# A change to a kernel

A Trainium2 kernel in raw Bass. Each change is traced through the code before it is run; then its result is given, and at the end why.

## The inputs

From the reference program:

~~~python
kernel_name = 'mk_gnn_ffn_d1_gnn_r8_d37eb0'
~~~

The reference program's inputs, by name, type and shape:

~~~text
x: float32 [6250, 256]
src: int32 [100000]
dst: int32 [100000]
L0_gnn_W1: float32 [512, 256]
L0_gnn_g1: float32 [512]
L0_gnn_b1: float32 [512]
L0_gnn_W2: float32 [256, 512]
L0_gnn_g2: float32 [256]
L0_gnn_b2: float32 [256]
L0_ffn_W1: float32 [256, 1024]
L0_ffn_b1: float32 [1024]
L0_ffn_Wg: float32 [1024, 8]
L0_ffn_bg: float32 [8]
L0_ffn_Wd: float32 [8, 1024, 256]
L0_ffn_bd: float32 [8, 256]
~~~

## The kernel

This version passes the check below. Parts that the changes do not touch are left out, as marked.

~~~python
from contextlib import ExitStack
import concourse.bass as bass
from concourse import mybir
F32, F16, I32, F32R = mybir.dt.float32, mybir.dt.float16, mybir.dt.int32, mybir.dt.float32r
I16, U8 = mybir.dt.int16, mybir.dt.uint8
ACT = mybir.ActivationFunctionType
ALU = mybir.AluOpType
AX = mybir.AxisListType
P = 128
N, C, IC, HID, NEXP, NE = 6250, 256, 512, 1024, 8, 100000
EPS = 1e-5
NT = -(-N // P)
NP_ = NT * P
LAST = N - (NT - 1) * P
KC, KI, KH = C // P, IC // P, HID // P
# ... lines 16 to 59 left out
def gnn_ffn_kernel(nc, x, src, dst, w1t, g1, b1, w2t, g2, b2, fw1, fb1, fwg, fbg, fwd, fbd, out, upto=99):
    with ExitStack() as ctx:
# ... lines 62 to 80 left out
        m.at = at
# ... lines 82 to 99 left out
        take = Place(m, R5)
# ... lines 101 to 106 left out
        m.id16 = small("id16", [P], F16)
# ... lines 108 to 143 left out
        m.ps = ctx.enter_context(nc.psum_tensor("ps", [P, 8, 512], F32))
# ... lines 145 to 148 left out
        m.xn_dram = nc.dram_tensor("xn_dram", [NP_, 2 * C], F16, kind="Internal").ap()
        m.w1_dram = nc.dram_tensor("w1_dram", [W1ITEMS, P, 2 * 512], F16, kind="Internal").ap()
        m.wd_dram = nc.dram_tensor("wd_dram", [WDITEMS, P, 2 * 512], F16, kind="Internal").ap()
# ... lines 152 to 154 left out
        m.sorted_h = nc.dram_tensor("sorted_h", [NEXP * REG + P, HID], F32, kind="Internal").ap()
# ... lines 156 to 172 left out
        m.gw = gate_weights(m)
# ... lines 174 to 196 left out
        last = dve.scalar_tensor_tensor(y, t, 1.5, y, ALU.add, ALU.mult)
# ... lines 198 to 202 left out
def prepare(nc, m, a):
# ... lines 204 to 212 left out
    at = lambda name, off, shape, dt: m.at(name, off, shape, dt)
# ... lines 214 to 218 left out
    take = Place(m, m.r3 + 37632)
# ... lines 220 to 224 left out
    take = Place(m, m.work)
# ... lines 226 to 228 left out
    tri, ones16, hist = take("tri", [P, P], F16), take("ones16", [P, P], F16), take("hist", [P, NT], F16)
# ... lines 230 to 243 left out
    S = m.short_sem
    s_pad, s_dst, s_src, s_low, s_words, s_packed, s_rows, s_kept = (S("a_" + n) for n in ("pad", "dst", "src", "low", "words", "packed", "rows", "kept"))
    s_const, s_oh, s_hist, s_histS, s_cnt, s_nrow = (S("a_" + n) for n in ("const", "oh", "hist", "histS", "cnt", "nrow"))
# ... lines 247 to 260 left out
    def sync(sp):
# ... lines 262 to 277 left out
        with nc.allow_non_contiguous_dma("batch norm's parameters to partitions"):
            for to, par in ((m.bn_g1, a.g1), (m.bn_b1, a.b1), (m.bn_g2, a.g2), (m.bn_b2, a.b2)):
                sp.dma_start(to[:, :], par.rearrange("(f p) -> p f", p=P)).then_inc(s_par, 16)
# ... lines 281 to 318 left out
    def gpsimd(pool):
        pool.iota(m.iota_r[:, :], [[1, P]], base=0, channel_multiplier=0, allow_small_or_imprecise_dtypes=True).then_inc(s_const, 1)
        pool.iota(m.iota_k[:, :], [[1, KEYS + 1]], base=0, channel_multiplier=0, allow_small_or_imprecise_dtypes=True).then_inc(s_const, 1)
        pool.memset(tri[:, :], 1.0).then_inc(s_const, 1)
# ... lines 323 to 377 left out
    def tensor(pe):
        pe.wait_ge(s_oh, 3)
# ... lines 380 to 386 left out
        pe.matmul(m.ps[:, 5, 0:NT], tri[:, :], hist[:, :], start=False, stop=True).then_inc(s_cnt, 1)
# ... lines 388 to 427 left out
    def vector(dve):
        link = chain_on(m, dve)
# ... lines 430 to 442 left out
        dve.scalar_tensor_tensor(half_words[:, :, 0], src_i[:, :], 2.0, low_i[:, :], ALU.mult, ALU.subtract).then_inc(s_words, 1)
        dve.wait_ge(s_const, 2)
        wide = lambda k, n: head_f[:, k, :].unsqueeze(2).to_broadcast([HP, NH, n])
        dve.tensor_tensor(oh_l[:, :, :], wide(0, P), m.iota_r[:HP, :].unsqueeze(1).to_broadcast([HP, NH, P]), ALU.is_equal).then_inc(s_oh, 1)
        high = m.iota_k[:HP, 0:NT].unsqueeze(1).to_broadcast([HP, NH, NT])
        dve.tensor_tensor(oh_h[:, :, :], wide(1, NT), high, ALU.is_equal).then_inc(s_oh, 1)
        dve.tensor_tensor(below[:, :, :], wide(1, NT), high, ALU.is_lt).then_inc(s_oh, 1)
# ... lines 450 to 506 left out
        dve.sem_inc(s_first, 1)
# ... lines 508 to 519 left out
        dve.sem_inc(s_col, 1)
# ... lines 521 to 525 left out
        for i in range(NT):
            if i == LISTS:
# ... lines 528 to 531 left out
                dve.sem_inc(s_lsp, 1)
# ... lines 533 to 536 left out
            dve.scalar_tensor_tensor(m.table1[:, i, C:], m.x[:, i, :], scale[:, i:i + 1], m.table1[:, i, :C],
                                     ALU.mult, ALU.subtract).then_inc(s_lo, 1)
# ... lines 539 to 547 left out
def store_table(sp, m, table, t0, t1, s_out):
    sp.dma_start(m.table_dram[t0 * P:t1 * P, :].rearrange("(t p) c -> p t c", p=P), table[:, t0:t1, :]).then_inc(s_out, 16)
# ... lines 550 to 564 left out
    order, at, extra = [], [], list(range(NBUILT, NG))
# ... lines 566 to 587 left out
def aggregate_tensors(m):
    a = Names()
    take = Place(m, m.work)
# ... lines 591 to 593 left out
    take = Place(m, x_at)
# ... lines 595 to 599 left out
    a.at, a.at_i, a.blk_i = take("x_at", [P, 1], F32), take("x_at_i", [1, 1], I32), take("x_blk_i", [1, 1], I32)
# ... lines 601 to 609 left out
    S = m.sem
    a.s_oh, a.s_build, a.s_adj = S("agg_oh"), S("agg_build"), S("agg_adj")
# ... lines 612 to 621 left out
def convert(m, a, args):
# ... lines 623 to 633 left out
    def load(sp, n):
# ... lines 635 to 640 left out
        if what == "abs":
            k, q = divmod(i, NEXP // 2)
            from_, to = args.fwd[2 * q:2 * q + 2, k * P:(k + 1) * P, :].rearrange("e p c -> p e c"), raw(n).rearrange("p (e c) -> p e c", c=C)
        elif what == "x":
            if i < XITEMS - 1:
                from_, to = args.x[2 * i * P:2 * (i + 1) * P, :].rearrange("(t p) c -> p t c", p=P), raw(n).rearrange("p (t c) -> p t c", c=C)
            else:
                sp.wait_ge(a.s_zero, 2)
                from_, to = args.x[(NT - 1) * P:N, :], raw(n)[:LAST, 0:C]
        elif what == "w1":
            k, half = divmod(i, 2)
            from_, to = args.fw1[k * P:(k + 1) * P, half * 512:(half + 1) * 512], raw(n)
        else:
            e, k = divmod(i, KH // 2)
            from_, to = args.fwd[e, 2 * k * P:2 * (k + 1) * P, :].rearrange("(t p) c -> p t c", p=P), raw(n).rearrange("p (t c) -> p t c", c=C)
        sp.dma_start(to, from_).then_inc(a.s_raw[n % RAWR], 16)
    def store(sp, n):
# ... lines 658 to 661 left out
        if what == "x":
            k = min(2, NT - 2 * i)
            to = m.xn_dram[2 * i * P:(2 * i + k) * P, :].rearrange("(t p) c -> p t c", p=P)
            from_ = parts(n)[:, 0:512 * k].rearrange("p (t c) -> p t c", c=512)
        else:
            to, from_ = (m.w1_dram if what == "w1" else m.wd_dram)[i, :, :], parts(n)
        sp.dma_start(to, from_).then_inc(a.s_put[(n - NABS) % PARTR], 16)
# ... lines 669 to 697 left out
    def low(dve, n):
# ... lines 699 to 713 left out
        if what == "x" and i == XITEMS - 1 - RAWR:
# ... lines 715 to 719 left out
            dve.sem_inc(a.s_cvlo, 1)
# ... lines 721 to 725 left out
def one_hots(dve, m, n):
# ... lines 727 to 734 left out
        last = dve.tensor_scalar(a.oh_k[:, n % OHR, i, :], m.iota_k[:, :], m.keyrem[:, 0, j, w:w + 1], None, ALU.is_equal)
    last.then_inc(a.s_oh, 1)
def build_group(pe, m, n):
    a, g = m.agg, n % GPB
    pe.wait_ge(a.s_oh, n + 1)
    if n >= 3:
        pe.wait_ge(a.s_adj, n - 2)
    at = 0
    for i in range(2):
        keys = window(2 * g + i)[2] * NT
        last = pe.matmul(m.ps[:, n % 3, at:at + keys], a.oh_r[:, n % OHR, i, :], a.oh_k[:, n % OHR, i, 0:keys],
                         start=True, stop=True)
# ... lines 747 to 758 left out
def self_loops(dve, m, q, piece):
    a = m.agg
    d0, d1, last = PIECES[piece]
    dve.wait_ge(a.s_adj, GPB * q + last + 1)
    diag = m.adj[:, q % 3, d0:d1, ORDER[q]]
    dve.tensor_tensor(diag, diag, m.id16[:, d0:d1], ALU.add).then_inc(a.s_loop, 1)
# ... lines 765 to 773 left out
def aggregate(nc, m, args, second, table, agg, dis, lead=None):
# ... lines 775 to 793 left out
    def again(eng, before, each, after=None):
# ... lines 795 to 806 left out
    def gather_one_hots(dve, n):
        if bat0 + n >= GOR:
            dve.wait_ge(a.s_gused, bat0 + n - GOR + 1)
        g, part = divmod(n, PT)
# ... lines 811 to 861 left out
    def v_again(dve):
        def before():
            def link(ins):
                ins.then_inc(a.x_init, 1)
                before.n += 1
                dve.wait_ge(a.x_init, before.n)
# ... lines 868 to 875 left out
            link(dve.tensor_tensor(a.cnt[:, :], m.bstart[:, 1:NT + 1], m.bstart[:, 0:NT], ALU.subtract))
# ... lines 877 to 881 left out
            for k in range(6):
                of, to, by = a.end[:, k % 2, :], a.end[:, 1 - k % 2, :], 1 << k
                dve.tensor_copy(to[:, 0:by], of[:, 0:by]).then_inc(a.x_end, 1)
                link(dve.tensor_tensor(to[:, by:NT], of[:, by:NT], of[:, 0:NT - by], ALU.add))
                dve.wait_ge(a.x_end, 6 * second + k + 1)
            link(dve.tensor_tensor(a.first[:, :], a.end[:, 0, :], a.cnt[:, :], ALU.subtract))
            link(dve.scalar_tensor_tensor(a.first[:, :], a.first[:, :], -float(XT * P), m.bstart[:, 0:NT], ALU.mult, ALU.add))
            link(dve.tensor_copy(a.sel[:, :], a.first[:, :]))
        def each(it):
            def link(ins, n):
                ins.then_inc(a.x_chain, 1)
                dve.wait_ge(a.x_chain, it * CHAIN + n)
# ... lines 894 to 903 left out
            link(dve.tensor_scalar(a.idl[:, :], m.id16[:, :], a.own[:, 0:1], None, ALU.mult), 11)
# ... lines 905 to 909 left out
            dve.sem_inc(a.x_at, 1)
            b = dve.value_load(a.blk_i[0:1, 0:1], min_val=0, max_val=NT - 1)
            dve.wait_ge(a.x_idx, it * 32 + 32)
            link(dve.tensor_scalar(a.loc[:, :], a.dst[:, :], a.base[:, 0:1], None, ALU.subtract), 17)
# ... lines 914 to 919 left out
            dve.sem_inc(a.x_tmp, 1)
# ... lines 921 to 928 left out
    def gather_batch(pe, n):
        g, part = divmod(n, PT)
        acc = m.ps[:, 5 + g % 2, :]
        if part == 0:
            if gb0 + g >= 2:
                pe.wait_ge(a.s_gev, gb0 + g - 1)
            pe.matmul(acc, m.id16[:, :], table[:, g, :], start=True, stop=False)
# ... lines 936 to 941 left out
    def turn_dense(pe, b):
        pe.wait_ge(a.s_dev, blk0 + b + 1)
        done = gb0 + sum(len(finished(i)) for i in range(b))
# ... lines 945 to 957 left out
    def t_main(pe):
        for i in range(nd + 1):
# ... lines 960 to 971 left out
            for c in range(NT):
# ... lines 973 to 985 left out
                if i < nd:
                    last = pe.matmul(acc, adj[:, :, c], table[:, c, :], start=c == 0, stop=c == NT - 1)
# ... lines 988 to 991 left out
    def t_again(pe):
        def each(it):
            pe.wait_ge(a.x_at, it + 1)
            pe.sem_inc(a.x_seen, 1)
# ... lines 996 to 998 left out
            pe.matmul(m.ps[:, 3, :], a.idl[:, :], table[:, bass.ds(b, 1), :].rearrange("p a c -> p (a c)"), start=True, stop=False)
# ... lines 1000 to 1038 left out
    def p_main(pool):
# ... lines 1040 to 1042 left out
        for n in range(nbat):
            g, part = divmod(n, PT)
# ... lines 1045 to 1050 left out
    def p_again(pool):
        def each(it):
            pool.wait_ge(a.x_idx, it * 32 + 32)
            pool.sem_inc(a.x_seen, 1)
# ... lines 1055 to 1087 left out
    def s_again(sp):
        def each(it):
            sp.wait_ge(a.x_at, it + 1)
            sp.sem_inc(a.x_seen, 1)
            at = sp.value_load(a.at_i[0:1, 0:1], min_val=0, max_val=NE)
            for to, pad in ((a.src, m.src_pad), (a.dst, m.dst_pad)):
                sp.dma_start(to[:, :], pad[bass.ds(at, XT * P)].rearrange("(p j) -> p j", j=XT)).then_inc(a.x_idx, 16)
# ... lines 1095 to 1126 left out
    def link(ins):
        m.chained += 1
        ins.then_inc(m.s_chain, 1)
        dve.wait_ge(m.s_chain, m.chained)
    return link
def linear(nc, m, a):
    take = Place(m, m.work)
# ... lines 1134 to 1140 left out
    take = Place(m, m.r4)
# ... lines 1142 to 1145 left out
    S = m.middle_sem
# ... lines 1147 to 1175 left out
    with nc.Block(no_gpsimd_drain=True) as block:
# ... lines 1177 to 1187 left out
        def _(pool):
# ... lines 1189 to 1192 left out
            pool.tensor_tensor(w2_lo[:, :, :], raw2[:, :, :], w2_hi[:, :, :].bitcast(F32), ALU.subtract).then_inc(s_w2lo, 1)
# ... lines 1194 to 1197 left out
            pool.tensor_tensor(rs[:, :], ve[:, :], mh[:, :], ALU.pow).then_inc(s_rs, 1)
# ... lines 1199 to 1207 left out
        def _(dve):
# ... lines 1209 to 1211 left out
            def w_low(q):
                f0, f1 = HALVES[q]
                dve.wait_ge(s_whi, q + 1)
                dve.tensor_tensor(w_lo[:, :, f0:f1], raw[:, :, f0:f1], w_hi[:, :, f0:f1].bitcast(F32), ALU.subtract).then_inc(s_wlo, 1)
            def low(s, par):
                dve.wait_ge(s_uhi, s + 1)
                dve.tensor_tensor(u_lo[:, par, :, :], m.agg1[:, :, cols1(s)], u_hi[:, par, :, :].bitcast(F32),
                                  ALU.subtract).then_inc(s_ulo, 1)
# ... lines 1220 to 1224 left out
            def step1(s, par, n):
                if n is None or n + 1 < NSB:
                    low(s + 1, 1 - par)
# ... lines 1228 to 1246 left out
            dve.tensor_tensor(m.aff_b1[:, :], m.bn_b1[:, :], tmp[:, :], ALU.subtract).then_inc(s_aff, 1)
# ... lines 1248 to 1253 left out
            dve.sem_inc(s_tlo, 4)
            def split(i, q, n):
# ... lines 1256 to 1258 left out
                dve.tensor_tensor(four(h_lo, q), h_all[:, :, :, bass.ds(i * P, P)], four(h_hi, q).bitcast(F32), ALU.subtract).then_inc(s_split, 1)
            def table_low(i, bank):
                dve.wait_ge(s_thi, i + 1)
                dve.scalar_tensor_tensor(m.table2[:, bass.ds(i, 1), C:].rearrange("p a c -> p (a c)"), m.ps[:, bank, 0:C],
                                         m.dis2[:, bass.ds(i, 1)], m.table2[:, bass.ds(i, 1), :C].rearrange("p a c -> p (a c)"),
                                         ALU.mult, ALU.subtract).then_inc(s_tlo, 1)
# ... lines 1265 to 1273 left out
        def _(act):
            act.sem_inc(s_h, 4)
# ... lines 1276 to 1279 left out
            def high(s, par):
                act.wait_ge(s_mm, 2 * s + 2)
                act.activation(u_hi[:, par, :, :], m.agg1[:, :, cols1(s)], ACT.Copy).then_inc(s_uhi, 1)
            def evacuate(s, par):
                for q in range(2):
                    act.wait_ge(s_mm, 2 * s + (q + 1 + 4))
                    act.activation(h_of[q][:, :, cols1(s)], m.ps[:, 4 * par + 2 * q:4 * par + 2 * q + 2, 0:SB], ACT.Copy).then_inc(s_h, 1)
            def step1(s, par, n):
                if n is None or n + 1 < NSB:
                    high(s + 1, 1 - par)
# ... lines 1290 to 1292 left out
                if n is None or n >= 1:
                    evacuate(s - 1, 1 - par)
# ... lines 1295 to 1304 left out
            def table_high(i, bank):
                act.wait_ge(s_mm2, i + (1 + 2))
                act.activation(m.table2[:, bass.ds(i, 1), :C].rearrange("p a c -> p (a c)"), m.ps[:, bank, 0:C], ACT.Copy,
# ... lines 1308 to 1321 left out
        def _(pe):
            pe.sem_inc(s_mm, 4)
            pe.wait_ge(s_wlo, 1)
            def step1(s, par, n):
                pe.wait_ge(s_ulo, s + 1)
                for q in range(2):
# ... lines 1328 to 1330 left out
                    for f in (2 * q, 2 * q + 1):
                        for t, (w, u) in enumerate(((w_hi, u_hi), (w_lo, u_hi), (w_hi, u_lo))):
                            for k in range(KC):
                                last = pe.matmul(m.ps[:, 4 * par + f, 0:SB], w[:, k, f * P:(f + 1) * P], u[:, par, k, :],
# ... lines 1335 to 1345 left out
            pe.sem_inc(s_mm2, 2)
# ... lines 1347 to 1356 left out
def finish_gnn(nc, m, a):
# ... lines 1358 to 1360 left out
    xnr = m.at("xn_ring", m.ring_at + RT * C * 4, [P, RT, 2 * C], F16)
    take = Place(m, m.work)
# ... lines 1363 to 1367 left out
    S = m.sem
    s_ve, s_mh, s_rs, s_aff, s_v, s_sum = (S("g_" + n) for n in ("ve", "mh", "rs", "aff", "v", "sum"))
    s_h, s_x1, s_ve3, s_rs3, s_shift3, s_wg = (S("g_" + n) for n in ("h", "x1", "ve3", "rs3", "shift3", "wg"))
# ... lines 1371 to 1374 left out
    gw = m.gw
    m.s_normed = S("g_normed")
    assert take.next <= m.work + 6144
    def sync(sp):
# ... lines 1379 to 1388 left out
        for q in range(len(groups) - RG):
            sp.wait_ge(s_x1, done[q])
            load(q + RG)
            if q == 3:
                sp.dma_start(gw.wg_raw[:, :, :], a.fwg.rearrange("(k p) e -> p k e", p=P)).then_inc(gw.s_par, 16)
                sp.dma_start(gw.bg[:, :], bass.AP(a.fbg.tensor, 0, [[0, P], [1, NEXP]])).then_inc(gw.s_par, 16)
        sp.dma_start(m.w1[:, :, :, :].rearrange("p n h c -> p n (h c)"), m.w1_dram.rearrange("n p f -> p n f")).then_inc(gw.s_w1, 16)
        sp.wait_ge(s_h, len(pairs))
    def gpsimd(pool, beside):
# ... lines 1398 to 1400 left out
        pool.tensor_tensor(rs2[:, :], ve2[:, :], mh[:, :KC], ALU.pow).then_inc(s_rs, 1)
        for q, (t0, k) in enumerate(groups):
            t = slice(t0, t0 + k)
            pool.wait_ge(s_ve3, q + 1)
            pool.tensor_tensor(rs3[:, t], ve3[:, t], mh[:, t], ALU.pow).then_inc(s_rs3, 1)
            if q in beside:
                beside[q]()
    def vector(dve, beside):
        link = chain_on(m, dve)
# ... lines 1410 to 1413 left out
        dve.scalar_tensor_tensor(ve2[:, :], e2[:, 0:1].to_broadcast([P, KC]), EPS, mv2[:, :, 1], ALU.mult, ALU.add).then_inc(s_ve, 1)
# ... lines 1415 to 1417 left out
        dve.tensor_tensor(b2[:, :], m.bn_b2[:, :], tmp[:, :], ALU.subtract).then_inc(s_aff, 1)
# ... lines 1419 to 1426 left out
        def stats(g):
# ... lines 1428 to 1430 left out
            for i in range(t0, t0 + k):
                dve.bn_stats(st3[:, i, :], m.rows[:, i, 0:C]).then_inc(s_sum, 1)
            if t0 + k == sum(groups[q]):
                first, n = groups[q]
                t = slice(first, first + n)
                dve.wait_ge(s_sum, first + n)
                for i in range(first, first + n):
                    last = dve.bn_aggr(mv3[:, i, :], st3[:, i, :])
                link(last)
                dve.tensor_scalar(ve3[:, t], mv3[:, t, 1], XSCALE ** -2, EPS * XSCALE ** -2, ALU.mult, ALU.add).then_inc(s_ve3, 1)
# ... lines 1441 to 1448 stand in the diff
            dve.wait_ge(s_rs3, q + 1)
            dve.scalar_tensor_tensor(shift3[:, t], mv3[:, t, 0], -1.0, rs3[:, t], ALU.mult, ALU.mult).then_inc(s_shift3, 1)
        for g in range(len(pairs) + 1):
            if g < len(pairs):
# ... lines 1453 to 1487 left out
    def tensor(pe, beside):
        for g, (t0, k) in enumerate(pairs):
# ... lines 1490 to 1495 left out
            for i in range(k):
                acc = m.ps[:, g % 4, i * C:(i + 1) * C]
                for n in range(2):
                    pe.matmul(acc, m.id16[:, :], xnr[:, (t0 + i) % RT, n * C:(n + 1) * C], start=n == 0, stop=False)
                for h in range(KC):
                    last = pe.matmul(acc[:, h * P:(h + 1) * P], m.agg2[:, h, (t0 + i) * P:(t0 + i + 1) * P], m.id32[:, :],
                                     start=False, stop=h == KC - 1)
# ... lines 1503 to 1509 stand in the diff
    lead.sync, lead.gpsimd, lead.vector, lead.scalar, lead.tensor = sync, gpsimd, vector, scalar, tensor
    return lead
def ffn_bounds(m, a):
    raw = m.at("w1f_abs", m.r1 + 20480, [P, KC, HID], F32)
    take = Place(m, m.r1 + 28672)
    wg_abs, babs = take("wg_abs", [P, KH, NEXP], F32), take("babs", [P, KH], F32)
    S = m.short_sem
    s_w1, s_b1, s_wabs, s_bp = (S("h_" + n) for n in ("w1", "b1", "wabs", "bp"))
    def on_sync(nc, sp):
        sp.dma_start(raw[:, :, :], a.fw1.rearrange("(k p) h -> p k h", p=P)).then_inc(s_w1, 16)
        with nc.allow_non_contiguous_dma("the bias of the hidden units to partitions"):
# ... lines 1521 to 1529 left out
        link = chain_on(m, dve)
# ... lines 1531 to 1541 left out
def ffn_powers(m):
# ... lines 1543 to 1552 left out
    def on_vector(dve, stage):
        link = chain_on(m, dve)
# ... lines 1555 to 1572 left out
        else:
# ... lines 1574 to 1579 left out
            inverse(inv[:, :], m.alpha[:, :])
            link(dve.tensor_scalar(m.beta[:, :], inv[:, :], low[:, 0:1], None, ALU.mult))
            dve.sem_inc(m.s_powers, 1)
    return turn, spread, on_vector
def ffn(nc, m, a, lead):
# ... lines 1585 to 1591 stand in the diff
REG = 6400
MAXT = 56
assert MAXT * P >= N + NEXP * (P - 1) - P + 1 and REG >= NP_ + P
RW = C + 4
NQ = -(-NT // QT)
NPAIR = -(-NT // 2)
CHUNKS = NQ * KH
# ... lines 1599 to 1605 stand in the diff
    return g
def gate(nc, m, a, lead):
    rows = m.rows
    wg, bg = m.gw.wg, m.gw.bg
    take = Place(m, m.gw.next)
# ... lines 1611 to 1616 stand in the diff
    oh, ohf = take("oh", [P, 2, QT, NEXP], F16), take("ohf", [P, 2, QT, NEXP], F32)
    rk, slotf, slot = take("rk", [P, QT, NEXP], F32), take("slotf", [P, QT], F32), take("slot", [P, NT], I32)
    valid, aside = take("valid", [P, 1], F32), take("aside", [P, 1], F32)
    prow = take("prow", [P, RW], F32)
    tv, count_i, count = take("tv", [64, 1], F32), take("count_i", [64, NEXP], I32), take("count", [64, NEXP], F32)
    sums = take("sums", [64, 2, 4 + NEXP], F32)
    limit, after, mine = take("limit", [64, NEXP], F32), take("after", [64, NEXP], F32), take("mine", [64, NEXP], F32)
    before, most, table = take("before", [64, 1], F32), take("most", [64, 1], F32), take("table", [64, 2], F32)
# ... lines 1625 to 1629 left out
    take = Place(m, m.ff_at + 8192)
    xt_hi, xt_lo = take("q_xt_hi", [P, 2, KC, QT * P], F16), take("q_xt_lo", [P, 2, KC, QT * P], F16)
    hf = take("q_hf", [P, HFR, QT * P], F32)
    h_hi, h_lo = take("q_h16_hi", [P, HRING, QT * P], F16), take("q_h16_lo", [P, HRING, QT * P], F16)
    turned = [take(f"turned{n}", [P, QT, 4, KH, 32], F32) for n in range(2)]
    assert take.next <= m.r5 + 9120
    turned.append(m.at("turned2", m.rows_at, [P, QT, 4, KH, 32], F32))
    LENT = 16
    part_of = lambda i: (i >= 4) + (i >= 6)
    in_part = lambda k: sum(min(QT, NT - QT * i) for i in range(NQ) if part_of(i) == k)
    assert LENT * RW * 4 >= 4 * QT * HID
    buffer_of = [0, 1, 0, 1, 0, 2, 1, 0, 2, 1, 0, 2, 1]
    S = m.sem
    s_tr, s_xthi, s_xt, s_up, s_gelu, s_ahigh, s_phigh, s_low, s_mix = (S("q_" + n) for n in (
        "tr", "xthi", "xt", "up", "gelu", "ahigh", "phigh", "low", "mix"))
# ... lines 1645 to 1660 stand in the diff
                      prow[:, 0:C].unsqueeze(1).to_broadcast([P, HID // C, C])).then_inc(s_padded, 16)
        eng.dma_start(m.sorted_rows[at, :], prow[:, :]).then_inc(s_padded, 16)
    def pair_cols(p):
# ... lines 1664 to 1675 stand in the diff
            eng.wait_ge(s_hscat[buffer_of[i]], 16 * QT * len(held))
        elif buffer_of[i] == 2:
            eng.wait_ge(s_scat[0], 16 * LENT)
    def turned_views(c):
# ... lines 1680 to 1686 stand in the diff
        def _(sp):
            lead.sync(sp)
            sp.wait_ge(s_const, 8)
            for e in range(NEXP + 1):
                blank(sp, slice(e * REG, e * REG + P))
# ... lines 1692 to 1698 left out
            for n in range(3):
                sp.wait_ge(s_hscat[n], 16 * sum(tiles(i) for i in range(NQ) if buffer_of[i] == n))
# ... lines 1701 to 1703 left out
        def _(pool):
            pool.iota(rows[:, :, C].bitcast(I32), [[P, NT]], base=0, channel_multiplier=1).then_inc(s_const, 1)
            pool.memset(tri[:, :], 1.0).then_inc(s_init, 1)
            pool.memset(prow[:, :], 0.0).then_inc(s_init, 1)
            pool.memset(valid[:, :], 1.0).then_inc(s_init, 1)
            pool.memset(sums[:, :, :], 0.0).then_inc(s_init, 1)
            pool.wait_ge(s_init, 4)
            pool.affine_select(out=tri[:, :], in_=tri[:, :], compare_op=ALU.is_ge, fill=0.0,
# ... lines 1712 to 1716 left out
            for t in (run, m.reg_base):
# ... lines 1718 to 1727 left out
            def high(c):
                i, h = divmod(c, KH)
                wide = tiles(i) * P
                pool.wait_ge(s_gelu, c + 1)
                if c >= HRING:
                    pool.wait_ge(s_mix, c - HRING + 1)
                pool.tensor_scalar(h_hi[:, c % HRING, 0:wide], hf[:, c % HFR, 0:wide], m.beta[:, h:h + 1], None, ALU.mult).then_inc(s_phigh, 1)
            def scatter_turned(i):
                pool.wait_ge(s_slot, i + 1)
                for j in range(tiles(i)):
                    pool.indirect_dma_start(m.sorted_h, bass.IndirectOffsetOnAxis(ap=slot[:, QT * i + j:QT * i + j + 1], axis=0),
                                            turned[buffer_of[i]][:, j, :, :, :].rearrange("p b k w -> p (b k w)"), None).then_inc(s_hscat[buffer_of[i]], 16)
            def scatter_rows(i, some=slice(None)):
                pool.wait_ge(s_prob, i + 1)
                for j in range(tiles(i))[some]:
                    t = QT * i + j
                    pool.indirect_dma_start(m.sorted_rows, bass.IndirectOffsetOnAxis(ap=slot[:, t:t + 1], axis=0),
                                            rows[:, t, :], None).then_inc(s_scat[part_of(i)], 16)
            lead.gpsimd(pool, {})
            for i in range(NQ + 1):
# ... lines 1748 to 1750 left out
                if i == 1:
                    pool.wait_ge(s_padded, 32 * (NEXP + 1))
# ... lines 1753 to 1758 left out
            for n in range(3):
                pool.wait_ge(s_hscat[n], 16 * sum(tiles(i) for i in range(NQ) if buffer_of[i] == n))
                pool.wait_ge(s_scat[n], 16 * in_part(n))
            x_gpsimd(pool)
        @block.tensor
        def _(pe):
            def transpose(p):
# ... lines 1766 to 1772 stand in the diff
                                            rows[:, 2 * p + j, k * P:(k + 1) * P], m.id32[:, :])
                last.then_inc(s_tr, 1)
            def hidden(c):
                i, h = divmod(c, KH)
                wide = tiles(i) * P
                if h == 0:
                    pe.wait_ge(s_xt, min(2 * i + 2, NPAIR))
                if c >= UB:
                    pe.wait_ge(s_gelu, c - UB + 1)
                half, at = divmod(h * P, 512)
                for q, (w, x) in enumerate(((0, xt_hi), (1, xt_hi), (0, xt_lo))):
                    for k in range(KC):
                        last = pe.matmul(m.ps[:, c % UB, 0:wide], m.w1[:, 2 * k + half, w, at:at + P], x[:, i % 2, k, 0:wide],
                                         start=q == 0 and k == 0, stop=q == 2 and k == KC - 1)
                last.then_inc(s_up, 1)
            def turn_and_logits(c):
                i, h = divmod(c, KH)
# ... lines 1790 to 1804 stand in the diff
                pe.wait_ge(s_oh, i + 1)
# ... lines 1806 to 1816 stand in the diff
            pe.wait_ge(s_const, 9)
            for c in range(CHUNKS + 6):
                i, h = divmod(c, KH)
                if c < CHUNKS:
# ... lines 1821 to 1823 left out
                if LATER <= c < CHUNKS + LATER:
# ... lines 1825 to 1827 left out
            pe.wait_ge(s_table, 1)
            for k in range(2):
                last = pe.transpose(m.ps[0:1, XB, 64 * k:64 * k + 64], table[:, k:k + 1], m.id32[0:64, 0:64])
            last.then_inc(s_tableT, 1)
            pe.wait_ge(s_table, 2)
            pe.matmul(m.ps[:, XB, 0:64], m.ones[0:64, :], spread[:, :], start=True, stop=True).then_inc(s_tableT, 1)
            x_tensor(pe)
        @block.scalar
        def _(act):
# ... lines 1837 to 1841 left out
            def gelu(c):
                i, h = divmod(c, KH)
                wide = tiles(i) * P
# ... lines 1845 to 1847 left out
                act.activation(hf[:, c % HFR, 0:wide], m.ps[:, c % UB, 0:wide], ACT.Gelu, bias=m.b1f[:, h:h + 1],
                               scale=m.unscale[:, 0:1]).then_inc(s_gelu, 1)
            def high(c):
                i, h = divmod(c, KH)
                wide = tiles(i) * P
# ... lines 1853 to 1855 left out
                if c >= HRING:
                    act.wait_ge(s_mix, c - HRING + 1)
                act.activation(h_hi[:, c % HRING, 0:wide], hf[:, c % HFR, 0:wide], ACT.Copy, scale=m.beta[:, h:h + 1]).then_inc(s_ahigh, 1)
            def keep_turned(c):
# ... lines 1860 to 1866 stand in the diff
                n = tiles(i)
                act.wait_ge(s_now, i + 1)
                if i >= 1:
                    act.wait_ge(s_prob, i)
                act.activation(powers[:, 0:n, :], now[:, 0:n, :], ACT.Tanh, scale=0.5).then_inc(s_pow, 1)
# ... lines 1872 to 1875 left out
            for c in range(CHUNKS + KH):
                i, h = divmod(c, KH)
                if c < CHUNKS:
                    gelu(c)
                if 1 <= c <= CHUNKS:
# ... lines 1881 to 1885 left out
                if LATER <= c < CHUNKS + LATER:
# ... lines 1887 to 1891 left out
        def _(dve):
            link = chain_on(m, dve)
            link(dve.memset(ones16[:, :], 1.0))
            def spare_slots():
                link(dve.tensor_scalar(aside[:, :], lane[:, :], float(NEXP * REG), None, ALU.add))
                link(dve.tensor_tensor(slotf[:, 0:1], aside[:, :], valid[:, :], ALU.mult))
                link(dve.tensor_tensor(aside[:, :], aside[:, :], slotf[:, 0:1], ALU.subtract))
            def xt_low(p):
                dve.wait_ge(s_xthi, p + 1)
                dve.tensor_tensor(xt_lo[pair_cols(p)], pair_bank(p), xt_hi[pair_cols(p)], ALU.subtract).then_inc(s_xt, 1)
            def low(c):
                i, h = divmod(c, KH)
                wide = tiles(i) * P
# ... lines 1905 to 1908 left out
                if c >= HRING:
                    dve.wait_ge(s_mix, c - HRING + 1)
                dve.scalar_tensor_tensor(h_lo[:, c % HRING, 0:wide], hf[:, c % HFR, 0:wide], m.beta[:, h:h + 1], h_hi[:, c % HRING, 0:wide],
                                         ALU.mult, ALU.subtract).then_inc(s_low, 1)
            def keep_turned(c):
                if c % KH in ACT_TURNED:
                    return
                room_turned(dve, c // KH)
# ... lines 1917 to 1938 stand in the diff
                lk(dve.tensor_tensor(ohf[:, par, t, :], sc[:, t, :], best[:, t].unsqueeze(2).to_broadcast([P, n, NEXP]), ALU.is_equal), 7)
                if n == 1:
                    link(dve.tensor_scalar(ohf[:, par, 0, :], ohf[:, par, 0, :], valid[:, 0:1], None, ALU.mult))
                dve.tensor_copy(oh[:, par, t, :], ohf[:, par, t, :]).then_inc(s_oh, 1)
            def place(i):
                n, par = tiles(i), i % 2
                t = slice(0, n)
                def lk(ins, k):
# ... lines 1947 to 1956 stand in the diff
                dve.tensor_copy(slot[:, QT * i:QT * i + n], slotf[:, t]).then_inc(s_slot, 1)
            def probability(i):
                n = tiles(i)
                t = slice(0, n)
                dve.wait_ge(s_pow, i + 1)
# ... lines 1962 to 1966 left out
                dve.tensor_scalar(rows[:, QT * i:QT * i + n, C + 3], total[:, t], m.inv_g[:, 0:1], None, ALU.mult).then_inc(s_prob, 1)
            def tile_table(beside):
                ends = slice(4, 4 + NEXP)
                every = slice(0, 64)
                link(dve.scalar_tensor_tensor(count_i[:, :], run[every, :], float(P - 1), m.reg_base[every, :], ALU.add, ALU.subtract))
                dve.scalar_tensor_tensor(limit[:, :], run[every, :], -float(P), m.reg_base[every, :], ALU.add, ALU.subtract)
# ... lines 1973 to 1981 left out
                link(dve.tensor_scalar(after[:, :], sums[:, 0, ends], tv[:, 0:1], None, ALU.is_le, ALU.add, accum_out=table[:, 1:2]))
                dve.tensor_scalar(limit[:, :], limit[:, :], 0.0, None, ALU.max)
                link(dve.tensor_tensor(after[:, :], after[:, :], count[:, :], ALU.mult))
                dve.tensor_scalar(mine[:, :], m.iota_k[every, 0:NEXP], table[:, 1:2], None, ALU.is_equal)
# ... lines 1986 to 1988 left out
                link(dve.tensor_tensor(before[:, :], tv[:, :], before[:, :], ALU.subtract))
                link(dve.tensor_scalar(within[:, :], before[:, :], float(P), most[:, 0:1], ALU.mult, ALU.min))
                link(dve.scalar_tensor_tensor(table[:, 0:1], table[:, 1:2], float(REG), within[:, :], ALU.mult, ALU.add))
                dve.tensor_scalar(table[:, 1:2], table[:, 1:2], float(NEXP - 1), None, ALU.min).then_inc(s_table, 1)
                dve.wait_ge(s_tableT, 1)
                dve.tensor_copy(m.tile_tab[0:1, :, :].rearrange("p a t -> p (a t)"), m.ps[0:1, XB, 0:128]).then_inc(m.s_tab, 1)
                link(dve.scalar_tensor_tensor(twice[:, :], before[:, :], float(P), within[:, :], ALU.mult, ALU.subtract))
                dve.tensor_scalar(spread[:, :], m.id32[every, 0:64], twice[:, 0:1], None, ALU.mult).then_inc(s_table, 1)
                beside()
                dve.wait_ge(s_tableT, 2)
                dve.tensor_scalar(m.again[:, :], m.ps[:, XB, 0:64], lane[:, 0:1], float(NP_), ALU.is_gt, ALU.mult).then_inc(m.s_again, 1)
            def bias_parts():
# ... lines 2001 to 2005 left out
                link(dve.scalar_tensor_tensor(bd_parts[lower, :], bd[lower, :], g_up[lower, 0:1], bd_parts[lower, :].bitcast(F32),
                                              ALU.mult, ALU.subtract))
                dve.wait_ge(s_scat[1], 16 * 2 * QT)
                dve.tensor_tensor(m.bd_rows[:, :, :], bd_parts[:, :].bitcast(F32).unsqueeze(1).to_broadcast([64, NEXP, C]),
                                  own[:, :].unsqueeze(2).to_broadcast([64, NEXP, C]), ALU.mult).then_inc(m.s_bdp, 1)
# ... lines 2011 to 2013 left out
                    xt_low(p)
            lead.vector(dve, {22: first})
            dve.wait_ge(s_const, 9)
            spare_slots()
# ... lines 2018 to 2023 stand in the diff
                    xt_low(2 * i + 3)
                if h == 7 and 2 * i + 4 < NPAIR:
                    xt_low(2 * i + 4)
                if 2 <= c < CHUNKS + 2:
                    keep_turned(c - 2)
                if h == 1 and 0 <= i - 1 < NQ:
                    choose(i - 1)
                if h == 3 and 0 <= i - 1 < NQ:
                    place(i - 1)
                if c == 8 * KH + 5:
                    bias_parts()
                if h == 6 and 0 <= i - 1 < NQ - 1:
# ... lines 2036 to 2042 left out
def experts(nc, m, a):
    back = m.at("back", m.rows_at, [P, HB, 4, KH, 32], F32)
    assert 4 * HB * HID <= 16 * RW * 4
    take = Place(m, m.rows_at + 24 * RW * 4)
# ... lines 2047 to 2050 left out
    take = Place(m, m.ff_at + 8192)
    kept = take("kept", [P, BODY, HID], F32)
    h_hi, h_lo = take("h16_hi", [P, HB, KH, P], F16), take("h16_lo", [P, HB, KH, P], F16)
    assert take.next <= m.r5 + 9120
    S = m.sem
# ... lines 2056 to 2069 left out
    def sync(sp):
        for i in range(MAXT):
# ... lines 2072 to 2075 left out
            from_ = m.sorted_h[bass.ds(at, P), :].rearrange("(b t) (h w) -> h t b w", t=32, h=4)
            for h in range(4):
                sp.dma_start(kept[32 * h:32 * h + 32, q, :].rearrange("p (b w) -> p b w", b=4), from_[h]).then_inc(s_kept[q], 16)
    def gpsimd(pool):
        pool.sem_inc(s_out, HB)
        pool.sem_inc(s_used, BODY)
        pool.wait_ge(m.s_again, 1)
        for i in range(MAXT):
            q = i % BODY
            pool.wait_ge(s_row[q], 16 * (i // BODY + 1))
            if i >= HB:
                pool.wait_ge(s_st[q % HB], 16 * (i // HB))
                pool.sem_inc(s_used, 1)
# ... lines 2089 to 2097 left out
    def tensor(pe):
        pe.sem_inc(s_down, HB)
# ... lines 2100 to 2114 left out
    def scalar(act):
        act.sem_inc(s_part, HB)
# ... lines 2117 to 2140 left out
    def vector(dve):
        dve.sem_inc(s_low, HB)
# ... lines 2143 to 2146 left out
        def step(i, q, k, n):
# ... lines 2148 to 2151 left out
            dve.tensor_tensor(h_lo[:, q % HB, :, :].rearrange("p k (b w) -> p k b w", b=4), by_chunk(back[:, q % HB, :, :, :]),
                              h_hi[:, q % HB, :, :].rearrange("p k (b w) -> p k b w", b=4), ALU.subtract).then_inc(s_low, 1)
# ... lines 2154 to 2178 left out
~~~

## The check

Each version is built for the chip and then run in the instruction-level simulator with its race detector on. The run must end, and the outputs must be finite and agree with the reference within bounds. A version can fail by a data race, a semaphore race, a deadlock, NaN or inf, wrong values, a read of memory that it has not written, or a refusal by the build. The simulator fills memory that was never written with NaN and refuses most reads of bytes that still belong to an earlier tile.

## Change 1, to the kernel above

~~~diff
--- before.py
+++ after.py
@@ -1441,8 +1441,9 @@
         def logit_weights():
             dve.wait_ge(gw.s_par, 32)
             link(dve.tensor_tensor(gw.wg_raw[:, :, :], gw.wg_raw[:, :, :], m.alpha[:, :].unsqueeze(2).to_broadcast([P, KH, NEXP]), ALU.mult))
-            link(dve.tensor_copy(gw.wg[:, :, 0:NEXP], gw.wg_raw[:, :, :]))
-            dve.tensor_tensor(gw.wg[:, :, NEXP:], gw.wg_raw[:, :, :], gw.wg[:, :, 0:NEXP], ALU.subtract).then_inc(s_wg, 1)
+            dve.tensor_copy(gw.wg[:, :, 0:P], m.id16[:, :].unsqueeze(1).to_broadcast([P, KH, P])).then_inc(s_wg, 1)
+            link(dve.tensor_copy(gw.wg[:, :, P:P + NEXP], gw.wg_raw[:, :, :]))
+            dve.tensor_tensor(gw.wg[:, :, P + NEXP:], gw.wg_raw[:, :, :], gw.wg[:, :, P:P + NEXP], ALU.subtract).then_inc(s_wg, 1)
         def shifts(q):
             first, n = groups[q]
             t = slice(first, first + n)
@@ -1503,7 +1504,7 @@
             last.then_inc(s_h, 1)
             if g in beside:
                 beside[g]()
-        pe.wait_ge(s_wg, 1)
+        pe.wait_ge(s_wg, 2)
         pe.wait_ge(gw.s_w1, 16)
         pe.wait_ge(s_x1, len(pairs))
     lead = Names()
@@ -1585,7 +1586,7 @@
     m.wd = m.at("wd", m.wd_at, [P, NEXP, KH // 2, 2, 2, C], F16)
     gate(nc, m, a, lead)
 QT, HFR, HRING = 4, 4, 6
-UB = 3
+UB = 2
 LATER = 3
 POOL_HIGH = (3,)
 ACT_TURNED = (1, 3, 5, 7)
@@ -1599,7 +1600,7 @@
 def gate_weights(m):
     g = Names()
     take = Place(m, m.work + 6144)
-    g.wg_raw, g.wg = take("wg_raw", [P, KH, NEXP], F32), take("wg", [P, KH, 2 * NEXP], F16)
+    g.wg_raw, g.wg = take("wg_raw", [P, KH, NEXP], F32), take("wg", [P, KH, P + 2 * NEXP], F16)
     g.bg = take("bgB", [P, NEXP], F32)
     g.next = take.next
     g.s_w1, g.s_par = m.sem("i_w1"), m.sem("i_par")
@@ -1611,6 +1612,7 @@
     tri, ones16 = take("tri", [P, P], F16), take("ones16", [P, P], F16)
     prio, run = take("prio", [P, NEXP], F32), take("run", [P, NEXP], F32)
     mx = take("mx", [P, QT], F32)
+    logits = take("logits", [P, QT, 2 * NEXP], F32)
     now, powers = take("now", [P, QT, NEXP], F32), take("powers", [P, QT, NEXP], F32)
     total = take("total", [P, QT], F32)
     sc, best = take("sc", [P, QT, NEXP], F32), take("best", [P, QT], F32)
@@ -1645,16 +1647,15 @@
     s_aturn, s_dturn = S("q_aturn"), S("q_dturn")
     s_hscat = [S(f"q_hscat{n}") for n in range(3)]
     s_scat = [S(f"q_scat{n}") for n in range(3)]
-    (s_const, s_oh, s_rk, s_slot, s_init, s_choose, s_place, s_lgfree, s_now, s_pow, s_prob, s_padded, s_table, s_tableT) = (S("i_" + n) for n in (
-        "const", "oh", "rk", "slot", "init", "choose", "place", "lgfree", "now", "pow", "prob", "padded", "table", "tableT"))
+    (s_const, s_oh, s_rk, s_slot, s_init, s_choose, s_place, s_sum, s_now, s_pow, s_prob, s_padded, s_table, s_tableT) = (S("i_" + n) for n in (
+        "const", "oh", "rk", "slot", "init", "choose", "place", "sum", "now", "pow", "prob", "padded", "table", "tableT"))
     m.s_wd, m.s_tab, m.s_bdp, m.s_again = S("i_wd"), S("i_tab"), S("i_bdp"), S("i_again")
     s_bd0, s_bd, s_sel = S("i_bd0"), S("i_bd"), S("i_sel")
-    LB, XB, TURN, RANKS = (3, 5), 4, 6, 256
+    RB, XB, TURN, RANKS = 2, 3, 4, 0
     tiles = lambda i: min(QT, NT - QT * i)
     pair_tiles = lambda p: min(2, NT - 2 * p)
     highs_by_act = lambda c: sum(n % KH not in POOL_HIGH for n in range(c))
     turns_by_act = lambda c: sum(n % KH in ACT_TURNED for n in range(c))
-    logit_bank = lambda i: LB[i % 2]
     rank_cols = lambda j: slice(RANKS + j * NEXP, RANKS + (j + 1) * NEXP)
     def blank(eng, at):
         eng.dma_start(m.sorted_h[at, :].rearrange("p (b c) -> p b c", c=C),
@@ -1664,12 +1665,15 @@
         i, half = divmod(p, 2)
         return (slice(None), i % 2, slice(None), slice(half * 2 * P, (half * 2 + pair_tiles(p)) * P))
     def pair_bank(p):
-        bank = 7 if p == 1 else XB
+        bank = (4, 7)[p] if p < 2 else XB
         return m.ps[:, bank, :].rearrange("p (k n) -> p k n", k=KC)[:, :, 0:pair_tiles(p) * P]
     def wait_turned(eng, c):
         if c:
             eng.wait_ge(s_aturn, turns_by_act(c))
             eng.wait_ge(s_dturn, c - turns_by_act(c))
+    def slots(c):
+        at = TURN + 2 * (c % 2)
+        return m.ps[:, at:at + 2, :].rearrange("p b (s w) -> p (b s) w", s=2)
     def room_turned(eng, i):
         held = [n for n in range(i) if buffer_of[n] == buffer_of[i]]
         if held:
@@ -1680,7 +1684,7 @@
         i, h = divmod(c, KH)
         n = tiles(i)
         return (turned[buffer_of[i]][:, 0:n, :, h, :],
-                m.ps[:, TURN + c % 2, 0:n * P].rearrange("p (j b w) -> p j b w", b=4, w=32))
+                slots(c)[:, 0:n, 0:P].rearrange("p j (b w) -> p j b w", w=32))
     x_sync, x_gpsimd, x_tensor, x_scalar, x_vector = experts(nc, m, a)
     with nc.Block(no_gpsimd_drain=True) as block:
         @block.sync
@@ -1766,7 +1770,7 @@
                 pe.wait_ge(m.s_normed, min(2 * p + 2, NT))
                 if p >= 2:
                     pe.wait_ge(s_xt, p)
-                bank = 7 if p == 1 else XB
+                bank = (4, 7)[p] if p < 2 else XB
                 for j in range(pair_tiles(p)):
                     for k in range(KC):
                         last = pe.transpose(m.ps[:, bank, k * 2 * P + j * P:k * 2 * P + (j + 1) * P],
@@ -1790,15 +1794,11 @@
                 pe.wait_ge(s_low, c + 1)
                 if c >= 2:
                     wait_turned(pe, c - 1)
-                if h == 0 and i >= 2:
-                    pe.wait_ge(s_lgfree, i - 1)
-                    pe.wait_ge(s_slot, i - 1)
+                    pe.wait_ge(s_sum, c - 1)
                 for j in range(tiles(i)):
                     for n, part in enumerate((h_hi, h_lo)):
                         tokens = part[:, c % HRING, j * P:(j + 1) * P]
-                        pe.matmul(m.ps[:, TURN + c % 2, j * P:(j + 1) * P], tokens, m.id16[:, :], start=n == 0, stop=n == 1)
-                        last = pe.matmul(m.ps[:, logit_bank(i), 16 * j:16 * j + 16], tokens, wg[:, h, :],
-                                         start=h == 0 and j == 0 and n == 0, stop=h == KH - 1 and j == tiles(i) - 1 and n == 1)
+                        last = pe.matmul(slots(c)[:, j, 0:P + 2 * NEXP], tokens, wg[:, h, :], start=n == 0, stop=n == 1)
                 last.then_inc(s_mix, 1)
             def ranks(i):
                 n, par = tiles(i), i % 2
@@ -1806,11 +1806,11 @@
                 if i >= 1:
                     pe.wait_ge(s_slot, i)
                 for j in range(n):
-                    pe.matmul(m.ps[:, logit_bank(i), rank_cols(j)], tri[:, :], oh[:, par, j, :], start=True, stop=j == 0)
+                    pe.matmul(m.ps[:, RB, rank_cols(j)], tri[:, :], oh[:, par, j, :], start=True, stop=j == 0)
                     for b in range(j):
-                        pe.matmul(m.ps[:, logit_bank(i), rank_cols(j)], ones16[:, :], oh[:, par, b, :], start=False, stop=b == j - 1)
+                        pe.matmul(m.ps[:, RB, rank_cols(j)], ones16[:, :], oh[:, par, b, :], start=False, stop=b == j - 1)
                 for j in range(n):
-                    last = pe.matmul(m.ps[:, logit_bank(i), rank_cols(QT)], ones16[:, :], oh[:, par, j, :],
+                    last = pe.matmul(m.ps[:, RB, rank_cols(QT)], ones16[:, :], oh[:, par, j, :],
                                      start=j == 0, stop=j == n - 1)
                 last.then_inc(s_rk, 1)
             lead.tensor(pe, {16: lambda: transpose(0), 18: lambda: transpose(1)})
@@ -1860,7 +1860,7 @@
                 if c % KH not in ACT_TURNED:
                     return
                 room_turned(act, c // KH)
-                act.wait_ge(s_mix, c + 1)
+                act.wait_ge(s_sum, c + 1)
                 to, from_ = turned_views(c)
                 act.activation(to, from_, ACT.Copy).then_inc(s_aturn, 1)
             def power(i):
@@ -1917,22 +1917,30 @@
                 dve.wait_ge(s_mix, c + 1)
                 to, from_ = turned_views(c)
                 dve.tensor_copy(to, from_).then_inc(s_dturn, 1)
+            def sum_logits(c):
+                i, h = divmod(c, KH)
+                to, from_ = logits[:, 0:tiles(i), :], slots(c)[:, 0:tiles(i), P:P + 2 * NEXP]
+                dve.wait_ge(s_mix, c + 1)
+                if h == 0:
+                    dve.tensor_copy(to, from_).then_inc(s_sum, 1)
+                else:
+                    dve.wait_ge(s_sum, c)
+                    dve.tensor_tensor(to, to, from_, ALU.add).then_inc(s_sum, 1)
             def choose(i):
                 n, par = tiles(i), i % 2
                 t = slice(0, n)
                 def lk(ins, k):
                     ins.then_inc(s_choose, 1)
                     dve.wait_ge(s_choose, i * 7 + k)
-                dve.wait_ge(s_mix, KH * (i + 1))
+                dve.wait_ge(s_sum, KH * (i + 1))
                 if i >= 1:
                     dve.wait_ge(s_pow, i)
-                ps = m.ps[:, logit_bank(i), 0:16 * n].rearrange("p (t e) -> p t e", e=16)
+                ps = logits[:, t, :]
                 l = now[:, t, :]
                 lk(dve.scalar_tensor_tensor(l, ps[:, :, 0:NEXP], m.inv_g[:, 0:1], bg[:, :].unsqueeze(1).to_broadcast([P, n, NEXP]), ALU.mult, ALU.add), 1)
                 lk(dve.scalar_tensor_tensor(l, ps[:, :, NEXP:], m.inv_g[:, 0:1], l, ALU.mult, ALU.add), 2)
                 lk(dve.tensor_reduce(mx[:, t], l, AX.X, ALU.max), 3)
                 lk(dve.tensor_tensor(l, l, mx[:, t].unsqueeze(2).to_broadcast([P, n, NEXP]), ALU.subtract), 4)
-                dve.sem_inc(s_lgfree, 1)
                 dve.sem_inc(s_now, 1)
                 lk(dve.scalar_tensor_tensor(sc[:, t, :], l, 0.0, prio[:, :].unsqueeze(1).to_broadcast([P, n, NEXP]), ALU.is_equal, ALU.mult), 5)
                 lk(dve.tensor_reduce(best[:, t], sc[:, t, :], AX.X, ALU.max), 6)
@@ -1947,10 +1955,10 @@
                     ins.then_inc(s_place, 1)
                     dve.wait_ge(s_place, i * 4 + k)
                 dve.wait_ge(s_rk, i + 1)
-                lk(dve.tensor_tensor(rk[:, t, :], m.ps[:, logit_bank(i), RANKS:RANKS + NEXP * n].rearrange("p (t e) -> p t e", e=NEXP),
+                lk(dve.tensor_tensor(rk[:, t, :], m.ps[:, RB, RANKS:RANKS + NEXP * n].rearrange("p (t e) -> p t e", e=NEXP),
                                      run[:, :].unsqueeze(1).to_broadcast([P, n, NEXP]), ALU.add), 1)
                 lk(dve.tensor_tensor(rk[:, t, :], rk[:, t, :], ohf[:, par, t, :], ALU.mult), 2)
-                lk(dve.tensor_tensor(run[:, :], run[:, :], m.ps[:, logit_bank(i), rank_cols(QT)], ALU.add), 3)
+                lk(dve.tensor_tensor(run[:, :], run[:, :], m.ps[:, RB, rank_cols(QT)], ALU.add), 3)
                 lk(dve.tensor_reduce(slotf[:, t], rk[:, t, :], AX.X, ALU.add), 4)
                 if n == 1:
                     link(dve.tensor_tensor(slotf[:, t], slotf[:, t], aside[:, :], ALU.add))
@@ -2018,6 +2026,8 @@
             xt_low(2)
             for c in range(CHUNKS + 7):
                 i, h = divmod(c, KH)
+                if 2 <= c < CHUNKS + 2:
+                    sum_logits(c - 2)
                 if c < CHUNKS:
                     low(c)
                 if h == 3 and 2 * i + 3 < NPAIR:
~~~

### Trace

**Step 1. Hunks in order.**
- `logit_weights`: DVE writes an identity into `gw.wg[:, :, 0:P]`; hi and lo weights move to P:P+8 and P+8:; `s_wg` now reaches 2.
- Lead PE wait: `s_wg` 2.
- `UB` 3 to 2: hidden banks 0 and 1.
- `wg` becomes [P, 8, 144] F16; new `logits` [P, 4, 16] F32.
- `s_lgfree` is replaced by `s_sum`; `RB, XB, TURN, RANKS = 2, 3, 4, 0`.
- `pair_bank` and `transpose`: pairs 0, 1 in banks 4, 7, the rest in bank 3.
- `slots(c)`: banks 4-5 or 6-7, four slots of 256 columns; `turned_views` reads columns 0:128.
- `turn_and_logits`: one 144-column matmul per part; waits `s_sum` c-1.
- `ranks` and `place`: bank 2.
- ACT `keep_turned` waits `s_sum` c+1; DVE gains `sum_logits`; `choose` reads `logits`.

**Step 2. Weights.** Is every column of `wg` written before PE reads it? The three writes cover 0:128, 128:136 and 136:144. The hi copy is linked before the subtract reads it. The identity copy adds 1 to `s_wg` and the subtract adds 1, so `pe.wait_ge(s_wg, 2)` needs both. The source `m.id16` was used by earlier blocks. All operands are SBUF, starting at partition 0, so VectorE may take them.

**Step 3. Matmul shape and accumulation.** For c=0, `slots(0)` is banks 4 and 5; j=0..3 start at bank 4 column 0, bank 4 column 256, bank 5 column 0, bank 5 column 256. The 144 columns end at 400 in the second slot, inside the bank. Does the start for j=1 harm j=0 in the same bank? The Trainium skill's PSUM page says that `first_mm` clears bits over the bank, not data. The j=0 group has already finished with n=1, so its sum stays. The merge of (b s) has strides 512 and 256, which is uniform. Columns 0:128 give hi+lo turned tokens; 128:144 give the hi and lo logits for one h.

**Step 4. The sum.** c=0: wait `s_mix` 1, copy, `s_sum` 1. c=1: wait `s_mix` 2 and `s_sum` 1, add, `s_sum` 2. c=8 has h=0 and copies afresh. Could that copy overwrite logits that `choose(0)` still needs? `sum_logits(7)` runs at DVE trip 9, `choose(0)` follows in that trip (h=1) and waits `s_sum` 8; its reads are closed by `lk` 1 and 2. `sum_logits(8)` comes at trip 10. Last: `sum_logits(103)` at trip 105, then `choose(12)` waits 104. For i=12 one tile is copied and one read. Scaling by `inv_g` stays after the sum, so values agree.

**Step 5. Bank reuse of slots.** PE at c=2 writes banks 4-5 again. It waits `wait_turned(pe, 1)`, covering the copy of chunk 0, and `s_sum` 1, covering its sum. At c=9: turned chunks below 8, and `s_sum` 8, cover chunk 7. Can ACT and DVE read one bank together? For odd h, ACT waits `s_sum` c+1, so DVE's read is over. For even h both readers are DVE. Meanwhile DVE summing chunk c+1 is on the other pair of banks.

**Step 6. Transpose banks.** Pair 0 goes to bank 4 at g=16 and pair 1 to bank 7 at g=18, while the lead uses `g % 4`, banks 0-3. Slots first overwrite bank 4 at `turn_and_logits(0)`, behind `hidden(0)`, whose `s_xt` 2 wait closes both pairs. Pair 2 enters bank 3, last used by the lead at an earlier g; `pe.wait_ge(s_x1, len(pairs))` ends the lead first. From then on `pe.wait_ge(s_xt, p)` guards bank 3. ACT's high reads precede each `xt_low` through `s_xthi`.

**Step 7. Ranks and hidden.** With one bank for ranks, `ranks(1)` waits `s_slot` 1; `place(0)` has by then finished both PSUM reads (`lk` 1 and 3). Ranks occupy columns 0:40. Bank 2 is no longer a hidden bank because `c % 2` gives 0 or 1. `hidden(2)` waits `s_gelu` 1, so bank 0 has been read; `hidden(103)` waits 102.

**Step 8. Cycle?** DVE trip c now opens with `sum_logits(c-2)`, needing `turn_and_logits(c-2)`, which PE runs at trip c+1 after `hidden(c+1)`, needing `gelu(c-1)`. Does anything there need DVE's `low(c)`? `gelu(c-1)` can need only `low(c-5)` through the ring of four, and the turn needs `low(c-2)` and `s_sum` c-3. With c=10: turn(8) needs low(8) and sum(6), from trip 8. ACT's turned copy of chunk 7 needs sum(7), trip 9. All lie earlier, so no cycle. At trip 11 `place(0)` needs `ranks(0)`, which needs `choose(0)` at trip 9; PE's exact place is left out. The same holds for transposes: lines 1821 to 1823 are left out. `hidden(8)` under UB=2 needs gelu(6), one chunk later than before, and ACT issues that before its trip 7. Tail: sum(103) needs turn(103) at PE trip 106, below 110.

**Step 9. Table phase.** XB is now 3. Its last pair, 24, was read before `hidden(96)`, and `s_table` comes after the loop. The final read by `m.again` is followed on DVE by the experts' vector work. The experts' banks are left out, so whether bank 3 meets an early write there is not shown; their pool waits on `m.s_again`.

**Step 10. Space.** `wg` grows by 8\*128\*2 = 2048 bytes, `logits` adds 256: 2304 bytes more from `m.work + 6144`. All later gate tensors in this region move through `take`. The end of this region and lines 1625 to 1629 are left out, so the total cannot be formed. The lead's assert concerns only the bytes below 6144.

**Step 11. Leftovers.** `s_lgfree` has its wait and its increment removed together; its former guard on the logit bank is replaced by the slots' guard. The old `s_slot` wait in the turn protected ranks in a shared bank, now separate. `logit_bank` has no printed use left.

**Step 12. Weighing.** No printed line gives a fault. The riskiest new access is PE rewriting a slot pair whose logit columns DVE still sums; `pe.wait_ge(s_sum, c - 1)` closes it. Remaining doubt lies in the 2304 bytes and in the unprinted schedule lines with UB=2. The forecast is a pass.

Verdict before the run: it passes the check (chance of passing: 77 in 100).

### Result

The version passed the check.

## Why change 1 passed

A near version failed with a data race:

~~~text
PsumBankConflict: PSUM bank conflict (core 0): DVE READ(ps) and the earlier Activation READ(ps) both use PSUM bank 6, partitions 0-31, and nothing orders them: the earlier instruction is Activation instruction #1143 and engine DVE is only synchronized with Activation instructions through #1142.
Prior Instruction I-25169 : ACT Activation wait:S[q_mix]>=2 out=[dt.float32@turned0_17399_set+32:[[4096, 128], [256, 16], [1, 32]]] in=[dt.float32@ps_set+3072:[[4096, 128], [256, 4], [1, 128]], 0, 1, 0] func=ActivationFunctionType.Copy  update:S[q_aturn]++1
[cut]
~~~

From that version to this one (the hunks that bear on the fault; 4 others are left out):

~~~diff
--- before.py
+++ after.py
@@ -1862,5 +1861,5 @@
                     return
                 room_turned(act, c // KH)
-                act.wait_ge(s_mix, c + 1)
+                act.wait_ge(s_sum, c + 1)
                 to, from_ = turned_views(c)
                 act.activation(to, from_, ACT.Copy).then_inc(s_aturn, 1)
@@ -2028,4 +2027,6 @@
             for c in range(CHUNKS + 7):
                 i, h = divmod(c, KH)
+                if 2 <= c < CHUNKS + 2:
+                    sum_logits(c - 2)
                 if c < CHUNKS:
                     low(c)
@@ -2036,5 +2037,4 @@
                 if 2 <= c < CHUNKS + 2:
                     keep_turned(c - 2)
-                    sum_logits(c - 2)
                 if h == 1 and 0 <= i - 1 < NQ:
                     choose(i - 1)
~~~

The easiest place to break is the new slot pair, which has two readers: DVE sums columns `P:P + 2 * NEXP` and, for odd `h`, ACT copies columns 0:128 of the same banks. The PSUM page says that any two engines on one bank and quadrant collide, reads against reads and disjoint columns included. Both waiting on `s_mix` would leave the two reads unordered.

The near version did exactly that. Its ACT Copy waits `S[q_mix]>=2`, so it is chunk 1, and it reads from `ps_set+3072`, which is 6 * 512, bank 6. The DVE read is not named; likely it is `sum_logits(1)`, whose `slots(1)` is banks 6 and 7.

Here ACT waits `act.wait_ge(s_sum, c + 1)`, and `s_sum` rises only when DVE's read of chunk c completes. DVE's next read of those banks, chunk c+2, follows PE's `wait_turned(pe, c - 1)` for that chunk, which includes ACT's copy of chunk c, and DVE learns of it through `s_mix`. With `sum_logits(c - 2)` issued at the head of the trip, ACT is released before `low(c)`; whether the old place would also pass was not run.

On a chip. No chip run of this version is shown, and a pass in the simulator leaves that open.

The trace in hindsight. The forecast was right. Step 5 decided it: for odd `h` "ACT waits `s_sum` c+1, so DVE's read is over", the line the near version lacks. Step 6 (`s_xthi`) and step 8 (the places of PE's and ACT's calls, `gelu`'s needs) rest partly on left-out lines. The pass settles the doubts of steps 8, 9 and 10 for the check: no deadlock with `UB = 2`, no reported conflict on bank 3 in the table phase, and the 2304 added bytes fit. The riskiest access named in step 12 was PE's rewrite; the near run shows the ACT and DVE reads as the sharper risk.

To carry over. When a change packs results for two reading engines into one PSUM bank, check that a semaphore orders the two reads, even at disjoint columns, and that the bank's next writer waits for both.
